# A change to a kernel

A Trainium2 kernel in Tile. Each change is traced through the code before it is run; then its result is given, and at the end why.

## The inputs

From the reference program:

~~~python
kernel_name = 'mk_flamingo_gated_d1_seqx_r4_d8d570'
~~~

The reference program's inputs, by name, type and shape:

~~~text
x: float32 [32, 256, 256]
ctx_1024: float32 [32, 77, 256]
mask_BxS2_if0: int32 [32, 77]
g_xattn: float32 [1]
g_ffn: float32 [1]
L0_xattn_W: float32 [256, 256]
L0_xattn_b: float32 [256]
L0_ffn_w_in: float32 [1024, 256]
L0_ffn_w_out: float32 [256, 512]
L0_ffn_w1: float32 [1024, 256]
L0_ffn_w2: float32 [8, 256, 512]
L0_ffn_wg: float32 [2, 256]
L0_ffn_we: float32 [8, 256]
L0_ffn_gb: float32 [2]
L0_ffn_eb: float32 [8]
~~~

## The kernel

This version passes the check below. Parts that the changes do not touch are left out, as marked.

~~~python
from contextlib import ExitStack
import concourse.bass as bass
import concourse.tile as tile
from concourse import mybir
from concourse._compat import with_exitstack
from concourse.masks import make_identity
F32 = mybir.dt.float32
I32 = mybir.dt.int32
AF = mybir.ActivationFunctionType
ALU = mybir.AluOpType
AX = mybir.AxisListType
P = 128
D = 256
NC_ = D // P
NH = 16
DH = D // NH
HB = P // DH
RG = 4
CH = 5
PR = 32 // DH
HW = 2
HID = 512
NM = HID // P
NE = 8
NG = 2
EPG = NE // NG
PAIRS = [(a, b) for a in range(EPG) for b in range(a + 1, EPG)]
NP = len(PAIRS)
NB = NG * NP
REC = HID + D + 4
BB = 2
EPS = 1e-5
AHEAD = 4
MASKED = -1.0e30
ALL_MASKED = -1.0e29
@with_exitstack
def kernel_body(
    ctx: ExitStack,
    tc: tile.TileContext,
    x: bass.AP,
    vd: bass.AP,
    kbd: bass.AP,
    mask: bass.AP,
    g_xattn: bass.AP,
    g_ffn: bass.AP,
    wT: bass.AP,
    b_o: bass.AP,
    w_inT: bass.AP,
    w1T: bass.AP,
    w_outT: bass.AP,
    w2T: bass.AP,
    wrT: bass.AP,
    b_r: bass.AP,
    bk: bass.AP,
    out: bass.AP,
):
    nc = tc.nc
    NBLK, SK = mask.shape[0], mask.shape[2]
    CR = vd.shape[1]
    PK = PR * SK
    TB = x.shape[0] // NBLK
    NT = TB // P
    QT = NT // BB
    NR = NG + NE
    NTOK = x.shape[0]
    LAG = NB * (P - 1) // P
    cpool = ctx.enter_context(tc.tile_pool(name="const", bufs=1))
    p1 = ctx.enter_context(tc.tile_pool(name="p1", bufs=1))
    p2 = ctx.enter_context(tc.tile_pool(name="p2", bufs=2))
    p3 = ctx.enter_context(tc.tile_pool(name="p3", bufs=3))
    p4 = ctx.enter_context(tc.tile_pool(name="p4", bufs=4))
    p5 = ctx.enter_context(tc.tile_pool(name="p5", bufs=5))
    ps_sc = ctx.enter_context(tc.tile_pool(name="ps_sc", bufs=1, space=bass.MemoryType.PSUM))
    ps = ctx.enter_context(tc.tile_pool(name="ps", bufs=4, space=bass.MemoryType.PSUM))
    def bank(name):
        return ps.tile([P, 512], F32, tag="ps", name=name)
    REG = NTOK + P
    EMPTY = NB // 2 * REG
    rows = tc.dram_tile([EMPTY + P, REC], F32, name="rows")
    puts = {}
    def put(ins, i):
        ins = ins.ins
        for group in ("put", "get"):
            tc.declare_no_dep(ins, group=group, reason="every record has rows of its own")
        tc.add_to_no_dep_group("put", ins)
        puts.setdefault(i, []).append(ins)
    def get(ins, i):
        ins = ins.ins
        needs = [p for k, v in puts.items() if k <= i for p in v]
        for p in needs:
            tc.add_manual_dep(
                ins, p.name,
                mybir.DependencyInfo(mybir.DependencyClass.Sync, mybir.DependencyReason.DATA),
                reason="its rows are among these",
            )
        tc.declare_no_dep(ins, group="put", keep=needs, reason="its rows were full before")
        tc.add_to_no_dep_group("get", ins)
    def done_with(ins):
        ins = ins.ins
        tc.declare_no_dep(ins, group="out", reason="every token has one row of out")
        tc.add_to_no_dep_group("out", ins)
    x_v = x.rearrange("(n t p) d -> n p t d", p=P, t=NT)
    def load(i):
        s = {"i": i}
        s["x"] = p2.tile([P, NT, D], F32, tag="x", name=f"x_{i}")
        for t in range(NT):
            nc.sync.dma_start(s["x"][:, t, :], x_v[i][:, t, :])
        s["kbd"] = p2.tile([P, BB, NC_, PR, SK], F32, tag="kbd", name=f"kbd_{i}")
        nc.sync.dma_start(s["kbd"].rearrange("p b c h k -> p b (c h k)"), kbd[i])
        s["mi"] = p2.tile([P, BB, SK], I32, tag="mi", name=f"mi_{i}")
        nc.sync.dma_start(s["mi"], mask[i].partition_broadcast(P))
        s["va"] = p2.tile([CR, BB, HW, CH, 2 * PR, DH], F32, tag="va", name=f"va_{i}")
        nc.sync.dma_start(s["va"].rearrange("p b w c a d -> p b (w c a d)"), vd[i])
        return s
    tgx = cpool.tile([P, 1], F32, tag="tgx", name="tgx")
    tgf = cpool.tile([P, 1], F32, tag="tgf", name="tgf")
    bo = cpool.tile([P, D], F32, tag="bo", name="bo")
    rb = cpool.tile([P, NR], F32, tag="rb", name="rb")
    wo_sb = cpool.tile([P, NC_, D], F32, tag="wo_sb", name="wo_sb")
    wr_sb = cpool.tile([P, NC_, P // NT], F32, tag="wr_sb", name="wr_sb")
    win_sb = cpool.tile([P, NC_, 2 * HID], F32, tag="win_sb", name="win_sb")
    w1_sb = cpool.tile([P, NC_, 2 * HID], F32, tag="w1_sb", name="w1_sb")
    wout_sb = cpool.tile([P, NM, D], F32, tag="wout_sb", name="wout_sb")
    w2_sb = cpool.tile([P, NM, NE * D], F32, tag="w2_sb", name="w2_sb")
    bks = cpool.tile([P, 5, NB], F32, tag="bks", name="bks")
    nc.scalar.dma_start(tgx, g_xattn.partition_broadcast(P))
    nc.scalar.dma_start(tgf, g_ffn.partition_broadcast(P))
    nc.scalar.dma_start(bo, b_o.partition_broadcast(P))
    nc.scalar.activation(tgx, tgx, AF.Tanh)
# ... lines 130 to 144 left out
    above = cpool.tile([P, P], F32, tag="above", name="above")
# ... lines 146 to 150 left out
    ones = cpool.tile([P, P], F32, tag="ones", name="ones")
    nc.gpsimd.memset(ones, 1.0)
    tok = cpool.tile([P, NTOK // P], I32, tag="tok", name="tok")
    nc.gpsimd.iota(tok, pattern=[[P, NTOK // P]], base=0, channel_multiplier=1)
    prow = cpool.tile([P, 1], F32, tag="prow", name="prow")
# ... lines 156 to 158 left out
    MAXS = LAG + NT + NB - 1
    slot = cpool.tile([P, MAXS], F32, tag="slot", name="slot")
    nc.gpsimd.iota(
        slot, pattern=[[1, MAXS]], base=0, channel_multiplier=0, allow_small_or_imprecise_dtypes=True
    )
    unit = cpool.tile([P, NB], F32, tag="unit", name="unit")
    nc.gpsimd.memset(unit, 1.0)
    cnt0 = p2.tile([P, NB], F32, tag="cnt", name="cnt_init")
    nc.gpsimd.memset(cnt0, 0.0)
    done0 = p2.tile([P, NB], F32, tag="done", name="done_init")
    nc.gpsimd.memset(done0, 0.0)
    none = cpool.tile([P, REC], F32, tag="none", name="none")
# ... lines 171 to 174 left out
    ident = cpool.tile([P, P], F32, tag="ident", name="ident")
    make_identity(nc, ident)
    nhalf = cpool.tile([P, NT], F32, tag="nhalf", name="nhalf")
    nc.gpsimd.memset(nhalf, -0.5)
    cmask = cpool.tile([P, QT, SK], F32, tag="cmask", name="cmask")
# ... lines 180 to 185 left out
    for k in range(2):
        ws = cpool.tile([P, NH, SK + 1], F32, tag=f"ws{k}", name=f"ws{k}")
        nc.gpsimd.memset(ws[:, :, SK : SK + 1], ALL_MASKED)
        wss.append(ws)
    low = cpool.tile([P, EPG, EPG], F32, tag="low", name="low")
# ... lines 191 to 195 left out
    def stats(st, src, t):
        bn = p3.tile([P, 6], F32, tag="bn", name="bn")
        nc.vector.bn_stats(bn, src)
        nc.vector.bn_aggr(st[:, t, :], bn)
    def rstd_of(var, name):
        n = var.shape[-1]
        ve = p3.tile([P, n], F32, tag=f"ve{n}", name=f"ve_{name}")
        nc.vector.tensor_scalar_add(ve, var, EPS)
        rs = p3.tile([P, n], F32, tag=f"rs{n}", name=f"rs_{name}")
        nc.gpsimd.tensor_tensor(rs, ve, nhalf[:, :n], ALU.pow)
        return rs
    def norm(src, mean, rs):
        xn = p3.tile([P, D], F32, tag="xn", name="xn")
        nc.vector.tensor_scalar(xn, src, mean, rs, ALU.subtract, ALU.mult)
        return xn
    def turn(tiles, dst, t):
        n = len(tiles)
        pt = bank("pt")[:, : NC_ * n * P]
        for c in range(NC_):
            for k, xn in enumerate(tiles):
                nc.tensor.transpose(
                    pt[:, (c * n + k) * P : (c * n + k + 1) * P], xn[:, c * P : (c + 1) * P], ident
                )
        nc.scalar.copy(
            dst[:, :, t * P : (t + n) * P], pt.rearrange("p (c q) -> p c q", c=NC_)
        )
    def first_stats(s, t):
        if t == 0:
            s["st"] = p2.tile([P, NT, 2], F32, tag="st", name=f"st_{s['i']}")
        stats(s["st"], s["x"][:, t, :], t)
        if t + 1 == NT:
            s["rs"] = rstd_of(s["st"][:, :, 1], f"a{s['i']}")
    def bias(s):
        i = s["i"]
        pad = p1.tile([P, BB, SK], F32, tag="pad", name=f"pad_{i}")
        nc.vector.tensor_scalar(pad, s["mi"], 1.0, MASKED, ALU.is_equal, ALU.mult)
        s["mb"] = p2.tile([P, BB, QT, SK], F32, tag="mb", name=f"mb_{i}")
        for b in range(BB):
            nc.vector.tensor_tensor(
                s["mb"][:, b], cmask, pad[:, b].unsqueeze(1).to_broadcast([P, QT, SK]), ALU.add
            )
    def normed(s, t):
        s["xq"] = [
            norm(s["x"][:, k, :], s["st"][:, k, 0:1], s["rs"][:, k : k + 1]) for k in (t, t + 1)
        ]
        for k in (t, t + 1):
            nc.gpsimd.tensor_tensor(s["x"][:, k, :], s["x"][:, k, :], bo, ALU.add)
    def queries(s, t):
        if t == 0:
            s["qT"] = p1.tile([P, NC_, TB], F32, tag="qT", name=f"qT_{s['i']}")
        turn(s.pop("xq"), s["qT"], t)
    def scores(s, t):
        i, b = s["i"], t // QT
        sc = ps_sc.tile([P, RG, 512], F32, tag="sc", name=f"sc_{i}_{t}")
        for c in range(NC_):
            for g in range(RG):
                rows_ = slice(g * 32, (g + 1) * 32)
                nc.tensor.matmul(
                    sc[:, g, c * PK : (c + 1) * PK],
                    lhsT=s["qT"][rows_, c, t * P : (t + 1) * P],
                    rhs=s["kbd"][rows_, b, c].rearrange("p h k -> p (h k)"),
                    start=True,
                    stop=True,
                )
        s["sc", t] = sc
    def masked(s, t):
        ws = wss[(s["i"] * NT + t) % len(wss)]
        nc.vector.tensor_tensor(
            ws[:, :, :SK].rearrange("p (g h) k -> p g h k", g=RG),
            s.pop(("sc", t))[:, :, : NC_ * PK].rearrange("p g (h k) -> p g h k", k=SK),
            s["mb"][:, t // QT, t % QT, :].unsqueeze(1).unsqueeze(1)
            .to_broadcast([P, RG, NH // RG, SK]),
            ALU.add,
        )
        s["ws", t] = ws
    def largest(s, t):
        i = s["i"]
        mx = p2.tile([P, NH], F32, tag="mx", name=f"mx_{i}_{t}")
        nc.vector.tensor_reduce(mx, s["ws", t], AX.X, ALU.max)
        nc.vector.tensor_scalar_mul(mx, mx, -(DH**-0.5))
        s["mx", t] = mx
        s["pr", t] = p2.tile([P, NH, SK], F32, tag="pr", name=f"pr_{i}_{t}")
        s["rc", t] = p2.tile([P, NH], F32, tag="rc", name=f"rc_{i}_{t}")
    def exps(s, t, heads):
        for h in heads:
            nc.scalar.activation(
                s["pr", t][:, h, :], s["ws", t][:, h, :SK], AF.Exp,
                bias=s["mx", t][:, h : h + 1], scale=DH**-0.5,
                accum_out=s["rc", t][:, h : h + 1],
            )
    def divided(s, t):
        pr, rc = s["pr", t], s.pop(("rc", t))
        nc.vector.reciprocal(rc, rc)
        nc.vector.tensor_tensor(
            pr, pr, rc.unsqueeze(2).to_broadcast([P, NH, SK]), ALU.mult
        )
    def transposed(s, t):
        i = s["i"]
        pr = s.pop(("pr", t)).rearrange("p h k -> p (h k)")
        aT = p2.tile([CR, HW * CH, P], F32, tag="aT", name=f"aT_{i}_{t}")
        for r0 in range(0, HW * CH, 4):
            n = min(4, HW * CH - r0)
            pt = bank(f"ptr_{i}_{t}_{r0}")
            for r in range(r0, r0 + n):
                row = r // CH * HB * SK + min(r % CH * CR, HB * SK - CR)
                nc.tensor.transpose(
                    pt[:CR, (r - r0) * P : (r - r0 + 1) * P], pr[:, row : row + CR], ident
                )
            nc.scalar.copy(
                aT[:, r0 : r0 + n, :].rearrange("k r q -> k (r q)"), pt[:CR, : n * P]
            )
        s["aT", t] = aT
    parts = sorted(
        (k - (q * PK // CR), q, k)
        for q in range(HB // PR)
        for k in range(CH)
        if k * CR < (q + 1) * PK and (k + 1) * CR > q * PK
    )
    def weighted(s, t):
        i, b = s["i"], t // QT
        vT = bank(f"vT_{i}_{t}")
        aT = s.pop(("aT", t))
        for w in range(HW):
            for n, q, k in parts:
                at = (q - k * CR // PK) * PR
                nc.tensor.matmul(
                    vT[q * PR * DH : (q + 1) * PR * DH, w * P : (w + 1) * P],
                    lhsT=s["va"][:, b, w, k, at : at + PR, :].rearrange("p a d -> p (a d)"),
                    rhs=aT[:, w * CH + k, :],
                    start=(n == 0),
                    stop=(k + 1) * CR >= (q + 1) * PK,
                    tile_position=(0, q * PR * DH),
                )
        oT = p2.tile([P, D], F32, tag="oT", name=f"oT_{i}_{t}")
        nc.scalar.copy(oT, vT[:, :D])
        s["oT", t] = oT
    def o_proj(s, t):
        i = s["i"]
        oT = s.pop(("oT", t))
        po = bank(f"po_{i}_{t}")
        for w in range(HW):
            nc.tensor.matmul(
                po[:, :D],
                lhsT=oT[:, w * P : (w + 1) * P],
                rhs=wo_sb[:, w, :],
                start=(w == 0),
                stop=(w == HW - 1),
            )
        s["po", t] = po
    def residual(s, t):
        i = s["i"]
        if t == 0:
            s["x1"] = p2.tile([P, NT, D], F32, tag="x1", name=f"x1_{i}")
            s["st2"] = p2.tile([P, NT, 2], F32, tag="st2", name=f"st2_{i}")
        x1 = s["x1"][:, t, :]
        nc.vector.scalar_tensor_tensor(
            x1, s.pop(("po", t))[:, :D], tgx, s["x"][:, t, :], ALU.mult, ALU.add
        )
        st2 = s["st2"]
        stats(st2, x1, t)
        s["rs2", t] = rstd_of(st2[:, t, 1:2], f"f{i}_{t}")
    def normed2(s, t):
        s["xn", t] = norm(s["x1"][:, t, :], s["st2"][:, t, 0:1], s.pop(("rs2", t)))
    def keep(s, t):
        if t == 0:
            s["xT"] = p2.tile([P, NC_, TB], F32, tag="xT", name=f"xT_{s['i']}")
        turn([s.pop(("xn", t))], s["xT"], t)
    def logits(s):
        i = s["i"]
        RW = P // NT
        plT = bank(f"plT_{i}")
        for c in range(NC_):
            for t in range(NT):
                nc.tensor.matmul(
                    plT[t * RW : (t + 1) * RW, :P],
                    lhsT=wr_sb[:, c, :],
                    rhs=s["xT"][:, c, t * P : (t + 1) * P],
                    start=(c == 0),
                    stop=(c == NC_ - 1),
                    tile_position=(0, t * RW),
                )
        lT = p2.tile([P, P], F32, tag="lT", name=f"lT_{i}")
        nc.scalar.copy(lT, plT[:, :P])
        s["lT"] = lT
    def choice(s):
        i = s["i"]
        RW = P // NT
        pl = bank(f"pl_{i}")
        nc.tensor.transpose(pl[:, :P], s.pop("lT"), ident)
        yield
        def small(tag, *shape):
            return p2.tile([P, NT, *shape], F32, tag=tag, name=f"{tag}_{i}")
        V = nc.vector
        lg = small("lg", NR)
        V.tensor_tensor(
            lg,
            pl[:, :P].rearrange("p (t r) -> p t r", r=RW)[:, :, :NR],
            rb.unsqueeze(1).to_broadcast([P, NT, NR]),
            ALU.add,
        )
        V.tensor_scalar_max(lg, lg, -3.0e38)
# ... lines 397 to 470 left out
        V.tensor_reduce(s["wab"], wt, AX.X, ALU.add)
    def places(s):
        V = nc.vector
# ... lines 474 to 481 left out
        pos = p2.tile([P, NT, NB], F32, tag="pos", name=f"pos_{i}")
        for t in range(NT):
            V.tensor_tensor(pos[:, t, :], rank[:, t, :], state["cnt"], ALU.add)
            cnt = p2.tile([P, NB], F32, tag="cnt", name=f"cnt_{i}_{t}")
# ... lines 486 to 492 left out
        posf = p2.tile([P, NT, 1], F32, tag="posf", name=f"posf_{i}")
        V.tensor_reduce(posf, pos, AX.X, ALU.add)
        s["pos"] = p2.tile([P, NT, 1], I32, tag="posi", name=f"posi_{i}")
        V.tensor_copy(s["pos"], posf)
    def listing(out_, name, i, n, total, last):
        V = nc.vector
        def small(tag, *shape, dt=F32):
            pool = p2 if tag == "item" else p1
            return pool.tile([P, *shape], dt, tag=f"{tag}{n}", name=f"{tag}_{name}")
# ... lines 502 to 512 left out
        before = small("before", NB)
# ... lines 514 to 526 left out
        at = small("at", n, NB)
# ... lines 528 to 532 left out
        def take(j, values):
            V.tensor_tensor(other, mine, values, ALU.mult)
            V.tensor_reduce(got[:, :, j : j + 1], other, AX.X, ALU.add)
# ... lines 536 to 547 left out
        if last:
# ... lines 549 to 553 left out
            V.tensor_tensor(end, to, end, ALU.is_ge)
            V.tensor_tensor(to, to, bks[:, 3, :], ALU.mult)
            V.tensor_tensor(to, to, bks[:, 0, :], ALU.add)
            V.scalar_tensor_tensor(to, end, float(NB * REG), to, ALU.mult, ALU.add)
            toi = small("toi", NB, dt=I32)
            V.tensor_copy(toi, to)
            for b in range(NB):
                put(nc.gpsimd.indirect_dma_start(
                    out=rows,
                    out_offset=bass.IndirectOffsetOnAxis(ap=toi[:, b : b + 1], axis=0),
                    in_=none,
                    in_offset=None,
                    bounds_check=EMPTY - 1,
                    oob_is_err=False,
                ), -1)
        if not last:
            add = small("add", NB)
            V.tensor_reduce(add, mine.rearrange("p s b -> p b s"), AX.X, ALU.add)
            done = p2.tile([P, NB], F32, tag="done", name=f"done_{name}")
            V.tensor_tensor(done, state["done"], add, ALU.add)
            state["done"] = done
        out_.extend((f"{name}_{k}", item, k, i) for k in range(n))
    def dense(s):
        i = s["i"]
        s["g"] = p1.tile([P, NM, TB], F32, tag="gT", name=f"gT_{i}")
        for m in range(NM):
            ab = []
            for half in range(2):
                ab.append(bank(f"ph_{i}_{m}_{half}"))
                f0 = half * HID + m * P
                for c in range(NC_):
                    nc.tensor.matmul(
                        ab[half][:, :TB],
                        lhsT=win_sb[:, c, f0 : f0 + P],
                        rhs=s["xT"][:, c, :],
                        start=(c == 0),
                        stop=(c == NC_ - 1),
                    )
                yield True
                if half == 0:
                    sa = p2.tile([P, TB], F32, tag="sa", name=f"sa_{i}_{m}")
                    nc.scalar.activation(sa, ab[0][:, :TB], AF.Tanh, scale=0.5)
                else:
                    nc.vector.scalar_tensor_tensor(
                        sa, sa, 1.0, ab[0][:, :TB], ALU.add, ALU.mult
                    )
                    nc.vector.tensor_tensor(s["g"][:, m, :], sa, ab[1][:, :TB], ALU.mult)
                yield
        for t in range(NT):
            ab = []
            for half in range(2):
                ab.append(bank(f"pr_{i}_{t}_{half}"))
                for c in range(NC_):
                    nc.tensor.matmul(
                        ab[half],
                        lhsT=s["xT"][:, c, t * P : (t + 1) * P],
                        rhs=w1_sb[:, c, half * HID : (half + 1) * HID],
                        start=(c == 0),
                        stop=(c == NC_ - 1),
                    )
                yield True
                if half == 0:
                    sa = p2.tile([P, HID], F32, tag="sa", name=f"sr_{i}_{t}")
                    nc.scalar.activation(sa, ab[0], AF.Tanh, scale=0.5)
                    rec = p3.tile([P, REC], F32, tag="rec", name=f"rec_{i}_{t}")
                    nc.gpsimd.tensor_copy(rec[:, HID + D : HID + D + 2], s["wab"][:, t, :])
                    nc.gpsimd.tensor_copy(
                        rec[:, HID + D + 2 : HID + D + 3].bitcast(I32),
                        tok[:, i * NT + t : i * NT + t + 1],
                    )
                    nc.gpsimd.memset(rec[:, HID + D + 3 : REC], 0.0)
                else:
                    nc.vector.scalar_tensor_tensor(sa, sa, 1.0, ab[0], ALU.add, ALU.mult)
                    nc.vector.tensor_tensor(rec[:, 0:HID], sa, ab[1], ALU.mult)
                yield
            py = bank(f"pys_{i}_{t}")
            for m in range(NM):
                nc.tensor.matmul(
                    py[:, :D],
                    lhsT=s["g"][:, m, t * P : (t + 1) * P],
                    rhs=wout_sb[:, m, :],
                    start=(m == 0),
                    stop=(m == NM - 1),
                )
            yield True
            nc.vector.scalar_tensor_tensor(
                rec[:, HID : HID + D], py[:, :D], tgf, s["x1"][:, t, :], ALU.mult, ALU.add
            )
            put(nc.gpsimd.indirect_dma_start(
                out=rows,
                out_offset=bass.IndirectOffsetOnAxis(ap=s["pos"][:, t, :], axis=0),
                in_=rec,
                in_offset=None,
            ), i)
            yield
    def pair_tile(one):
        name, item, k, i = one
        r = p5.tile([P, REC], F32, tag="r", name=f"r_{name}")
        first = nc.sync.value_load(item[0:1, k, 0:1], min_val=0, max_val=EMPTY)
        get(nc.sync.dma_start(r, rows[bass.ds(first, P), :]), i)
        yield
        e_at = [
            nc.tensor.value_load(item[0:1, k, 1 + j : 2 + j], min_val=0, max_val=(NE - 1) * D)
            for j in range(2)
        ]
        yield
        ids = r[:, HID + D + 2 : HID + D + 3].bitcast(I32)
        pt = bank(f"hp_{name}")
        for m in range(NM):
            nc.tensor.transpose(pt[:, m * P : (m + 1) * P], r[:, m * P : (m + 1) * P], ident)
        hT = p2.tile([P, NM, P], F32, tag="hT", name=f"hT_{name}")
        nc.scalar.copy(hT.rearrange("p m q -> p (m q)"), pt)
        yield
        py = bank(f"py_{name}")
        for j in range(2):
            for m in range(NM):
                nc.tensor.matmul(
                    py[:, j * D : (j + 1) * D],
                    lhsT=hT[:, m, :],
                    rhs=w2_sb[:, m, bass.ds(e_at[j], D)],
                    start=(m == 0),
                    stop=(m == NM - 1),
                )
            yield
        acc = p3.tile([P, D], F32, tag="acc", name=f"acc_{name}")
        src = r[:, HID : HID + D]
        for j in range(2):
            nc.vector.scalar_tensor_tensor(
                acc,
                py[:, j * D : (j + 1) * D],
                r[:, HID + D + j : HID + D + j + 1],
                src,
                ALU.mult,
                ALU.add,
            )
            src = acc
        done_with(nc.gpsimd.indirect_dma_start(
            out=out,
            out_offset=bass.IndirectOffsetOnAxis(ap=ids, axis=0),
            in_=acc,
            in_offset=None,
            bounds_check=NTOK - 1,
            oob_is_err=False,
        ))
    def pair_tiles(gens):
        if gens:
            next(gens[0])
        for k, g in enumerate(gens):
            if k + AHEAD < len(gens):
                next(gens[k + AHEAD])
            if k + 1 < len(gens):
                next(gens[k + 1])
            next(g)
            yield True
            yield
            next(g)
            yield True
            next(g, None)
            if k + 2 < len(gens):
                next(gens[k + 2])
            yield
    def units(s, queue):
        gens = [pair_tile(k) for k in queue]
        for k, half in enumerate(dense(s)):
            if k == 4 * NM:
                for g in gens[:AHEAD]:
                    next(g)
            if k + 1 == 4 * NM + 6 * NT:
                for g in gens[:2]:
                    next(g)
            yield half
        yield from pair_tiles(gens)
    lens, begins, n_done = [0], [0], 0
    for i in range(NBLK):
        begins.append(begins[-1] + 2 * NM + 3 * NT + 2 * lens[i])
        n = max(NT * (i + 1) - LAG - n_done, 0) if i + 1 < NBLK else 0
        lens.append(n)
        n_done += n
    n_rest = NBLK * NT + NB - 1 - n_done
    events = []
    def at(place, fn, pe=False):
        events.append((place + 0.5 * pe, len(events), fn))
    def steps(gen, *places_, pe=()):
        for k, place in enumerate(places_):
            at(place, lambda: next(gen, None), pe=k in pe)
    blocks, queues, rest = {0: first, 1: second}, {0: []}, []
    def tile_events(b, t, e):
        at(e, lambda: scores(blocks[b], t), pe=True)
        at(e + 1, lambda: masked(blocks[b], t))
        at(e + 2, lambda: largest(blocks[b], t))
        for k in range(4):
            at(e + 3 + k / 2, lambda k=k: exps(blocks[b], t, range(k * 4, k * 4 + 4)))
        at(e + 5.2, lambda: divided(blocks[b], t))
        at(e + 8, lambda: transposed(blocks[b], t), pe=True)
        at(e + 10, lambda: weighted(blocks[b], t), pe=True)
        at(e + 11, lambda: o_proj(blocks[b], t), pe=True)
        at(e + 12, lambda: residual(blocks[b], t))
        at(e + 14, lambda: normed2(blocks[b], t))
        at(e + 15, lambda: keep(blocks[b], t), pe=True)
    def start_choice(b):
        blocks[b]["choice"] = choice(blocks[b])
        next(blocks[b]["choice"])
    def start_places(b):
        blocks[b]["places"] = places(blocks[b])
        next(blocks[b]["places"])
    def start_listing(b):
        s, last = blocks[b], b + 1 == NBLK
        queues[b + 1] = []
        s["listing"] = listing(
            rest if last else queues[b + 1], "last" if last else f"q{b}",
            NBLK if last else b, n_rest if last else lens[b + 1], s["cnt"], last,
        )
    def go(b, what):
        next(blocks[b][what], None)
    for b in range(NBLK):
        e = begins[b]
        gap = 3 if b < 2 else (e - begins[b - 1]) / NT
        s0 = e - 17 - (NT - 1) * gap
        if b >= 2:
            at(begins[b - 2] - 3, lambda b=b: blocks.update({b: load(b)}))
        for t in range(NT):
            at(s0 - 9 + t, lambda b=b, t=t: first_stats(blocks[b], t))
        at(s0 - 5, lambda b=b: bias(blocks[b]))
        for k, t in enumerate(range(0, NT, 2)):
            at(s0 - 4 + 2 * k, lambda b=b, t=t: normed(blocks[b], t))
            at(s0 - 4 + 2 * k, lambda b=b, t=t: queries(blocks[b], t), pe=True)
        for t in range(NT):
            tile_events(b, t, s0 + t * gap)
        at(e - 1, lambda b=b: logits(blocks[b]), pe=True)
        at(e, lambda b=b: start_choice(b), pe=True)
        for k in (1, 2, 3.5):
            at(e + k, lambda b=b: go(b, "choice"))
        at(e + 4, lambda b=b: start_places(b), pe=True)
        for k in (5, 6):
            at(e + k, lambda b=b: go(b, "places"))
        if b + 1 == NBLK or lens[b + 1]:
            at(e + 7, lambda b=b: start_listing(b))
            for k in range(5):
                at(e + 7 + k, lambda b=b: go(b, "listing"))
    events.sort(key=lambda v: v[:2])
    def due(place):
        while events and events[0][0] <= place:
            events.pop(0)[2]()
    with tc.manual_schedule(
        engines={
# ... lines 799 to 801 left out
    ):
        due(-0.5)
        now = 0
        for b in range(NBLK):
            for half in units(blocks[b], queues.get(b, [])):
                if half:
                    due(now)
                else:
                    due(now + 0.5)
                    now += 1
        assert not events
        gens = [pair_tile(k) for k in rest]
        for g in gens[:AHEAD]:
# ... lines 815 to 817 left out
        for _ in pair_tiles(gens):
# ... lines 819 to 822 left out
):
# ... lines 824 to 828 left out
    B, SQ, _ = x.shape
    SK = ctx.shape[1]
    NBLK = B // BB
    grouped = ctx.reshape(NBLK, BB, SK, D)
    heads = [
        c * HB + g * PR + a
        for w in range(HW) for g in (2 * w, 2 * w + 1) for c in range(NC_) for a in range(PR)
    ]
    CR = -(-HB * SK // CH)
# ... lines 838 to 879 left out
    for name, a in ins.items():
        a = np.ascontiguousarray(a)
        arrays[f"in_{name}"] = a
        args.append(
            nc.dram_tensor(f"in_{name}", a.shape, mybir.dt.from_np(a.dtype), kind="ExternalInput").ap()
        )
    res = nc.dram_tensor("out_0", (B * SQ, D), F32, kind="ExternalOutput").ap()
# ... lines 887 to 891 left out
~~~

## The check

Each version is built for the chip and then run in the instruction-level simulator with its race detector on. The run must end, and the outputs must be finite and agree with the reference within bounds. A version can fail by a data race, a semaphore race, a deadlock, NaN or inf, wrong values, a read of memory that it has not written, or a refusal by the build. The simulator fills memory that was never written with NaN and refuses most reads of bytes that still belong to an earlier tile. Tile gives a tile its slot at its first write; tiles of one tag take their slots in the order in which the code first writes them, while other ready work may be reordered; a deadlock over slots is found when the kernel is built. The race detector takes semaphore waits and drains, with what follows from them, as order. Queue order serves between TensorE's matmuls and transposes, except in the row-tile case below; on another engine it does not order a compute instruction's write after an earlier compute instruction's read, whatever the distance. It also counts as data races, when nothing orders them, two engines on one PSUM bank and 32-partition quadrant, reads included; two matmuls from different row tiles of one tiling mode into one bank and quadrant; and two Pool instructions in which different Q7 cores both read or both write the same 16 partitions, the cores being counted from each operand's start partition. A wait on an engine's compute instruction covers its earlier compute instructions. Most reads of SBUF or PSUM bytes last written under another tensor's name are refused, padding included.

## Change 1, to the kernel above

~~~diff
--- before.py
+++ after.py
@@ -33,6 +33,30 @@
 AHEAD = 4
 MASKED = -1.0e30
 ALL_MASKED = -1.0e29
+PLACES = {
+    "s0": (11, 17, 17, 17, 17, 17),
+    "gap": (3, 3, 5, 5, 5.5, 7),
+    "stats": (-9, -9, -9, -9, -9, -9), "stats_gap": (1, 1, 1, 1, 1, 1),
+    "bias": (-5, -5, -5, -5, -5, -5),
+    "normed": (-4, -4, -4, -4, -4, -4), "normed_gap": (2, 2, 2, 2, 2, 2),
+    "queries": (-4, -4, -4, -4, -4, -4), "queries_copy": (0, 0, 0, 0, 0, 0),
+    "scores": (0, 0, 0, 0, 0, 0),
+    "masked": (1, 1, 1, 1, 1, 1), "largest": (2, 2, 2, 2, 2, 2),
+    "exps": (3, 3, 3, 3, 3, 3), "exps_gap": (0.5, 0.5, 0.5, 0.5, 0.5, 0.5),
+    "divided": (5.2, 5.2, 5.2, 5.2, 5.2, 5.2),
+    "transposed": (8, 8, 8, 8, 8, 8), "aT": (0, 0, 0, 0, 0, 0),
+    "weighted": (10, 10, 10, 10, 10, 10), "oT": (0, 0, 0, 0, 0, 0),
+    "o_proj": (11, 11, 11, 11, 11, 11),
+    "residual": (12, 12, 12, 12, 12, 12), "stats2": (12, 12, 12, 12, 12, 12),
+    "normed2": (14, 14, 14, 14, 14, 14),
+    "keep": (15, 15, 15, 15, 15, 15), "xT": (0, 0, 0, 0, 0, 0),
+    "logits": (11, -1, -1, -1, -1, -1), "lT": (0, 0, 0, 0, 0, 0),
+    "choice": (12, 0, 0, 0, 0, 0), "choice1": (13, 1, 1, 1, 1, 1), "choice2": (14, 2, 2, 2, 2, 2),
+    "choice3": (14.5, 3.5, 3.5, 3.5, 3.5, 3.5),
+    "places": (15, 4, 4, 4, 4, 4), "places1": (16, 5, 5, 5, 5, 5), "places2": (16, 6, 6, 6, 6, 6),
+    "listing": (7, 7, 7, 7, 7, 7), "listing_gap": (1, 1, 1, 1, 1, 1),
+    "load": (3, 3, 1, 3, 3, 3),
+}
 @with_exitstack
 def kernel_body(
     ctx: ExitStack,
@@ -102,7 +126,7 @@
     x_v = x.rearrange("(n t p) d -> n p t d", p=P, t=NT)
     def load(i):
         s = {"i": i}
-        s["x"] = p2.tile([P, NT, D], F32, tag="x", name=f"x_{i}")
+        s["x"] = p3.tile([P, NT, D], F32, tag="x", name=f"x_{i}")
         for t in range(NT):
             nc.sync.dma_start(s["x"][:, t, :], x_v[i][:, t, :])
         s["kbd"] = p2.tile([P, BB, NC_, PR, SK], F32, tag="kbd", name=f"kbd_{i}")
@@ -216,7 +240,7 @@
                 nc.tensor.transpose(
                     pt[:, (c * n + k) * P : (c * n + k + 1) * P], xn[:, c * P : (c + 1) * P], ident
                 )
-        nc.scalar.copy(
+        return lambda: nc.scalar.copy(
             dst[:, :, t * P : (t + n) * P], pt.rearrange("p (c q) -> p c q", c=NC_)
         )
     def first_stats(s, t):
@@ -243,9 +267,10 @@
     def queries(s, t):
         if t == 0:
             s["qT"] = p1.tile([P, NC_, TB], F32, tag="qT", name=f"qT_{s['i']}")
-        turn(s.pop("xq"), s["qT"], t)
+        s["qT", t] = turn(s.pop("xq"), s["qT"], t)
     def scores(s, t):
         i, b = s["i"], t // QT
+        assert ("qT", t // 2 * 2) not in s
         sc = ps_sc.tile([P, RG, 512], F32, tag="sc", name=f"sc_{i}_{t}")
         for c in range(NC_):
             for g in range(RG):
@@ -277,6 +302,7 @@
         s["pr", t] = p2.tile([P, NH, SK], F32, tag="pr", name=f"pr_{i}_{t}")
         s["rc", t] = p2.tile([P, NH], F32, tag="rc", name=f"rc_{i}_{t}")
     def exps(s, t, heads):
+        s["exps", t] = s.get(("exps", t), 0) + len(heads)
         for h in heads:
             nc.scalar.activation(
                 s["pr", t][:, h, :], s["ws", t][:, h, :SK], AF.Exp,
@@ -285,12 +311,14 @@
             )
     def divided(s, t):
         pr, rc = s["pr", t], s.pop(("rc", t))
+        assert s.pop(("exps", t)) == NH
         nc.vector.reciprocal(rc, rc)
         nc.vector.tensor_tensor(
             pr, pr, rc.unsqueeze(2).to_broadcast([P, NH, SK]), ALU.mult
         )
     def transposed(s, t):
         i = s["i"]
+        assert ("rc", t) not in s
         pr = s.pop(("pr", t)).rearrange("p h k -> p (h k)")
         aT = p2.tile([CR, HW * CH, P], F32, tag="aT", name=f"aT_{i}_{t}")
         for r0 in range(0, HW * CH, 4):
@@ -301,7 +329,7 @@
                 nc.tensor.transpose(
                     pt[:CR, (r - r0) * P : (r - r0 + 1) * P], pr[:, row : row + CR], ident
                 )
-            nc.scalar.copy(
+            s["aTc", t, r0 // 4] = lambda r0=r0, n=n, pt=pt: nc.scalar.copy(
                 aT[:, r0 : r0 + n, :].rearrange("k r q -> k (r q)"), pt[:CR, : n * P]
             )
         s["aT", t] = aT
@@ -315,6 +343,7 @@
         i, b = s["i"], t // QT
         vT = bank(f"vT_{i}_{t}")
         aT = s.pop(("aT", t))
+        assert not any(("aTc", t, k) in s for k in range(3))
         for w in range(HW):
             for n, q, k in parts:
                 at = (q - k * CR // PK) * PR
@@ -326,8 +355,10 @@
                     stop=(k + 1) * CR >= (q + 1) * PK,
                     tile_position=(0, q * PR * DH),
                 )
-        oT = p2.tile([P, D], F32, tag="oT", name=f"oT_{i}_{t}")
-        nc.scalar.copy(oT, vT[:, :D])
+        s["vT", t] = vT
+    def gathered(s, t):
+        oT = p2.tile([P, D], F32, tag="oT", name=f"oT_{s['i']}_{t}")
+        nc.scalar.copy(oT, s.pop(("vT", t))[:, :D])
         s["oT", t] = oT
     def o_proj(s, t):
         i = s["i"]
@@ -348,22 +379,26 @@
             s["x1"] = p2.tile([P, NT, D], F32, tag="x1", name=f"x1_{i}")
             s["st2"] = p2.tile([P, NT, 2], F32, tag="st2", name=f"st2_{i}")
         x1 = s["x1"][:, t, :]
+        s["res", t] = True
         nc.vector.scalar_tensor_tensor(
             x1, s.pop(("po", t))[:, :D], tgx, s["x"][:, t, :], ALU.mult, ALU.add
         )
+    def stats2(s, t):
         st2 = s["st2"]
-        stats(st2, x1, t)
+        assert s.pop(("res", t))
+        stats(st2, s["x1"][:, t, :], t)
         s["rs2", t] = rstd_of(st2[:, t, 1:2], f"f{i}_{t}")
     def normed2(s, t):
         s["xn", t] = norm(s["x1"][:, t, :], s["st2"][:, t, 0:1], s.pop(("rs2", t)))
     def keep(s, t):
         if t == 0:
             s["xT"] = p2.tile([P, NC_, TB], F32, tag="xT", name=f"xT_{s['i']}")
-        turn([s.pop(("xn", t))], s["xT"], t)
+        s["xT", t] = turn([s.pop(("xn", t))], s["xT"], t)
     def logits(s):
         i = s["i"]
         RW = P // NT
         plT = bank(f"plT_{i}")
+        assert len(s["kept"]) == NT
         for c in range(NC_):
             for t in range(NT):
                 nc.tensor.matmul(
@@ -374,8 +409,10 @@
                     stop=(c == NC_ - 1),
                     tile_position=(0, t * RW),
                 )
-        lT = p2.tile([P, P], F32, tag="lT", name=f"lT_{i}")
-        nc.scalar.copy(lT, plT[:, :P])
+        s["plT"] = plT
+    def turned(s):
+        lT = p2.tile([P, P], F32, tag="lT", name=f"lT_{s['i']}")
+        nc.scalar.copy(lT, s.pop("plT")[:, :P])
         s["lT"] = lT
     def choice(s):
         i = s["i"]
@@ -573,79 +610,103 @@
             V.tensor_tensor(done, state["done"], add, ALU.add)
             state["done"] = done
         out_.extend((f"{name}_{k}", item, k, i) for k in range(n))
-    def dense(s):
+    def shared(s, t0, n):
         i = s["i"]
-        s["g"] = p1.tile([P, NM, TB], F32, tag="gT", name=f"gT_{i}")
+        if t0 == 0:
+            s["g"] = p1.tile([P, NM, TB], F32, tag="gT", name=f"gT_{i}")
+        assert s["kept"] >= set(range(t0, t0 + n))
+        cols = slice(t0 * P, (t0 + n) * P)
         for m in range(NM):
             ab = []
             for half in range(2):
-                ab.append(bank(f"ph_{i}_{m}_{half}"))
+                ab.append(bank(f"ph_{i}_{m}_{half}_{t0}"))
                 f0 = half * HID + m * P
                 for c in range(NC_):
                     nc.tensor.matmul(
-                        ab[half][:, :TB],
+                        ab[half][:, : n * P],
                         lhsT=win_sb[:, c, f0 : f0 + P],
-                        rhs=s["xT"][:, c, :],
+                        rhs=s["xT"][:, c, cols],
                         start=(c == 0),
                         stop=(c == NC_ - 1),
                     )
+                if n < NT and half == 0:
+                    continue
                 yield True
-                if half == 0:
-                    sa = p2.tile([P, TB], F32, tag="sa", name=f"sa_{i}_{m}")
-                    nc.scalar.activation(sa, ab[0][:, :TB], AF.Tanh, scale=0.5)
-                else:
+                if half == 0 or n < NT:
+                    sa = p2.tile([P, TB], F32, tag="sa", name=f"sa_{i}_{m}_{t0}")[:, : n * P]
+                    nc.scalar.activation(sa, ab[0][:, : n * P], AF.Tanh, scale=0.5)
+                if half == 1:
                     nc.vector.scalar_tensor_tensor(
-                        sa, sa, 1.0, ab[0][:, :TB], ALU.add, ALU.mult
+                        sa, sa, 1.0, ab[0][:, : n * P], ALU.add, ALU.mult
                     )
-                    nc.vector.tensor_tensor(s["g"][:, m, :], sa, ab[1][:, :TB], ALU.mult)
+                    nc.vector.tensor_tensor(s["g"][:, m, cols], sa, ab[1][:, : n * P], ALU.mult)
                 yield
-        for t in range(NT):
-            ab = []
-            for half in range(2):
-                ab.append(bank(f"pr_{i}_{t}_{half}"))
-                for c in range(NC_):
-                    nc.tensor.matmul(
-                        ab[half],
-                        lhsT=s["xT"][:, c, t * P : (t + 1) * P],
-                        rhs=w1_sb[:, c, half * HID : (half + 1) * HID],
-                        start=(c == 0),
-                        stop=(c == NC_ - 1),
-                    )
-                yield True
-                if half == 0:
-                    sa = p2.tile([P, HID], F32, tag="sa", name=f"sr_{i}_{t}")
-                    nc.scalar.activation(sa, ab[0], AF.Tanh, scale=0.5)
-                    rec = p3.tile([P, REC], F32, tag="rec", name=f"rec_{i}_{t}")
-                    nc.gpsimd.tensor_copy(rec[:, HID + D : HID + D + 2], s["wab"][:, t, :])
-                    nc.gpsimd.tensor_copy(
-                        rec[:, HID + D + 2 : HID + D + 3].bitcast(I32),
-                        tok[:, i * NT + t : i * NT + t + 1],
-                    )
-                    nc.gpsimd.memset(rec[:, HID + D + 3 : REC], 0.0)
-                else:
-                    nc.vector.scalar_tensor_tensor(sa, sa, 1.0, ab[0], ALU.add, ALU.mult)
-                    nc.vector.tensor_tensor(rec[:, 0:HID], sa, ab[1], ALU.mult)
-                yield
-            py = bank(f"pys_{i}_{t}")
-            for m in range(NM):
+    def routed(s, t):
+        i = s["i"]
+        assert t in s["kept"]
+        ab = []
+        for half in range(2):
+            ab.append(bank(f"pr_{i}_{t}_{half}"))
+            for c in range(NC_):
                 nc.tensor.matmul(
-                    py[:, :D],
-                    lhsT=s["g"][:, m, t * P : (t + 1) * P],
-                    rhs=wout_sb[:, m, :],
-                    start=(m == 0),
-                    stop=(m == NM - 1),
+                    ab[half],
+                    lhsT=s["xT"][:, c, t * P : (t + 1) * P],
+                    rhs=w1_sb[:, c, half * HID : (half + 1) * HID],
+                    start=(c == 0),
+                    stop=(c == NC_ - 1),
                 )
             yield True
-            nc.vector.scalar_tensor_tensor(
-                rec[:, HID : HID + D], py[:, :D], tgf, s["x1"][:, t, :], ALU.mult, ALU.add
-            )
-            put(nc.gpsimd.indirect_dma_start(
-                out=rows,
-                out_offset=bass.IndirectOffsetOnAxis(ap=s["pos"][:, t, :], axis=0),
-                in_=rec,
-                in_offset=None,
-            ), i)
+            if half == 0:
+                sa = p2.tile([P, HID], F32, tag="sa", name=f"sr_{i}_{t}")
+                nc.scalar.activation(sa, ab[0], AF.Tanh, scale=0.5)
+            else:
+                rec = p4.tile([P, REC], F32, tag="rec", name=f"rec_{i}_{t}")
+                s["rec", t] = rec
+                nc.vector.scalar_tensor_tensor(sa, sa, 1.0, ab[0], ALU.add, ALU.mult)
+                nc.vector.tensor_tensor(rec[:, 0:HID], sa, ab[1], ALU.mult)
             yield
+    def sums(s, t):
+        i = s["i"]
+        rec = s.pop(("rec", t))
+        py = bank(f"pys_{i}_{t}")
+        for m in range(NM):
+            nc.tensor.matmul(
+                py[:, :D],
+                lhsT=s["g"][:, m, t * P : (t + 1) * P],
+                rhs=wout_sb[:, m, :],
+                start=(m == 0),
+                stop=(m == NM - 1),
+            )
+        yield True
+        nc.gpsimd.tensor_copy(rec[:, HID + D : HID + D + 2], s["wab"][:, t, :])
+        nc.gpsimd.tensor_copy(
+            rec[:, HID + D + 2 : HID + D + 3].bitcast(I32),
+            tok[:, i * NT + t : i * NT + t + 1],
+        )
+        nc.gpsimd.memset(rec[:, HID + D + 3 : REC], 0.0)
+        nc.vector.scalar_tensor_tensor(
+            rec[:, HID : HID + D], py[:, :D], tgf, s["x1"][:, t, :], ALU.mult, ALU.add
+        )
+        put(nc.gpsimd.indirect_dma_start(
+            out=rows,
+            out_offset=bass.IndirectOffsetOnAxis(ap=s["pos"][:, t, :], axis=0),
+            in_=rec,
+            in_offset=None,
+        ), i)
+        yield
+    def dense(s):
+        if s["i"] == 0:
+            for t0 in range(0, NT, QT):
+                yield from shared(s, t0, QT)
+                for t in range(t0, t0 + QT):
+                    yield from routed(s, t)
+            for t in range(NT):
+                yield from sums(s, t)
+            return
+        yield from shared(s, 0, NT)
+        for t in range(NT):
+            yield from routed(s, t)
+            yield from sums(s, t)
     def pair_tile(one):
         name, item, k, i = one
         r = p5.tile([P, REC], F32, tag="r", name=f"r_{name}")
@@ -714,6 +775,7 @@
             yield
     def units(s, queue):
         gens = [pair_tile(k) for k in queue]
+        assert len(queue) == lens[s["i"]]
         for k, half in enumerate(dense(s)):
             if k == 4 * NM:
                 for g in gens[:AHEAD]:
@@ -737,19 +799,37 @@
         for k, place in enumerate(places_):
             at(place, lambda: next(gen, None), pe=k in pe)
     blocks, queues, rest = {0: first, 1: second}, {0: []}, []
+    def place(b, what):
+        return PLACES[what][min(b, 5)]
     def tile_events(b, t, e):
-        at(e, lambda: scores(blocks[b], t), pe=True)
-        at(e + 1, lambda: masked(blocks[b], t))
-        at(e + 2, lambda: largest(blocks[b], t))
+        def p(what):
+            return e + place(b, what)
+        at(p("scores"), lambda: scores(blocks[b], t), pe=True)
+        at(p("masked"), lambda: masked(blocks[b], t))
+        at(p("largest"), lambda: largest(blocks[b], t))
         for k in range(4):
-            at(e + 3 + k / 2, lambda k=k: exps(blocks[b], t, range(k * 4, k * 4 + 4)))
-        at(e + 5.2, lambda: divided(blocks[b], t))
-        at(e + 8, lambda: transposed(blocks[b], t), pe=True)
-        at(e + 10, lambda: weighted(blocks[b], t), pe=True)
-        at(e + 11, lambda: o_proj(blocks[b], t), pe=True)
-        at(e + 12, lambda: residual(blocks[b], t))
-        at(e + 14, lambda: normed2(blocks[b], t))
-        at(e + 15, lambda: keep(blocks[b], t), pe=True)
+            at(
+                p("exps") + k * place(b, "exps_gap"),
+                lambda k=k: exps(blocks[b], t, range(k * 4, k * 4 + 4)),
+            )
+        at(p("divided"), lambda: divided(blocks[b], t))
+        at(p("transposed"), lambda: transposed(blocks[b], t), pe=True)
+        for k in range(3):
+            at(
+                p("transposed") + 0.5 + place(b, "aT"),
+                lambda k=k: blocks[b].pop(("aTc", t, k))(),
+            )
+        at(p("weighted"), lambda: weighted(blocks[b], t), pe=True)
+        at(p("weighted") + 0.5 + place(b, "oT"), lambda: gathered(blocks[b], t))
+        at(p("o_proj"), lambda: o_proj(blocks[b], t), pe=True)
+        at(p("residual"), lambda: residual(blocks[b], t))
+        at(p("stats2"), lambda: stats2(blocks[b], t))
+        at(p("normed2"), lambda: normed2(blocks[b], t))
+        at(p("keep"), lambda: keep(blocks[b], t), pe=True)
+        at(p("keep") + 0.5 + place(b, "xT"), lambda: kept(b, t))
+    def kept(b, t):
+        blocks[b].pop(("xT", t))()
+        blocks[b].setdefault("kept", set()).add(t)
     def start_choice(b):
         blocks[b]["choice"] = choice(blocks[b])
         next(blocks[b]["choice"])
@@ -767,29 +847,32 @@
         next(blocks[b][what], None)
     for b in range(NBLK):
         e = begins[b]
-        gap = 3 if b < 2 else (e - begins[b - 1]) / NT
-        s0 = e - 17 - (NT - 1) * gap
+        gap = place(b, "gap")
+        s0 = e - place(b, "s0") - (NT - 1) * gap
         if b >= 2:
-            at(begins[b - 2] - 3, lambda b=b: blocks.update({b: load(b)}))
+            at(begins[b - 2] - place(b, "load"), lambda b=b: blocks.update({b: load(b)}))
         for t in range(NT):
-            at(s0 - 9 + t, lambda b=b, t=t: first_stats(blocks[b], t))
-        at(s0 - 5, lambda b=b: bias(blocks[b]))
+            at(s0 + place(b, "stats") + t * place(b, "stats_gap"), lambda b=b, t=t: first_stats(blocks[b], t))
+        at(s0 + place(b, "bias"), lambda b=b: bias(blocks[b]))
         for k, t in enumerate(range(0, NT, 2)):
-            at(s0 - 4 + 2 * k, lambda b=b, t=t: normed(blocks[b], t))
-            at(s0 - 4 + 2 * k, lambda b=b, t=t: queries(blocks[b], t), pe=True)
+            at(s0 + place(b, "normed") + k * place(b, "normed_gap"), lambda b=b, t=t: normed(blocks[b], t))
+            q = s0 + place(b, "queries") + k * place(b, "normed_gap")
+            at(q, lambda b=b, t=t: queries(blocks[b], t), pe=True)
+            at(q + 0.5 + place(b, "queries_copy"), lambda b=b, t=t: blocks[b].pop(("qT", t))())
         for t in range(NT):
             tile_events(b, t, s0 + t * gap)
-        at(e - 1, lambda b=b: logits(blocks[b]), pe=True)
-        at(e, lambda b=b: start_choice(b), pe=True)
-        for k in (1, 2, 3.5):
-            at(e + k, lambda b=b: go(b, "choice"))
-        at(e + 4, lambda b=b: start_places(b), pe=True)
-        for k in (5, 6):
-            at(e + k, lambda b=b: go(b, "places"))
+        at(e + place(b, "logits"), lambda b=b: logits(blocks[b]), pe=True)
+        at(e + place(b, "logits") + 0.5 + place(b, "lT"), lambda b=b: turned(blocks[b]))
+        at(e + place(b, "choice"), lambda b=b: start_choice(b), pe=True)
+        for k in range(1, 4):
+            at(e + place(b, f"choice{k}"), lambda b=b: go(b, "choice"))
+        at(e + place(b, "places"), lambda b=b: start_places(b), pe=True)
+        for k in range(1, 3):
+            at(e + place(b, f"places{k}"), lambda b=b: go(b, "places"))
         if b + 1 == NBLK or lens[b + 1]:
-            at(e + 7, lambda b=b: start_listing(b))
+            at(e + place(b, "listing"), lambda b=b: start_listing(b))
             for k in range(5):
-                at(e + 7 + k, lambda b=b: go(b, "listing"))
+                at(e + place(b, "listing") + k * place(b, "listing_gap"), lambda b=b: go(b, "listing"))
     events.sort(key=lambda v: v[:2])
     def due(place):
         while events and events[0][0] <= place:
~~~

### Trace

1. Hunks in order.
 - `PLACES` is a table of event places per block.
 - `load`: `x` moves from `p2` to `p3`.
 - `turn` returns its copy as a lambda; `queries` and `keep` store it.
 - `scores`, `divided`, `transposed`, `weighted` and `logits` gain asserts. The `aT`, `oT` and `lT` copies become separate events.
 - `residual` is split into `residual` and `stats2`.
 - `dense` becomes `shared`, `routed` and `sums`, with another order for block 0. `rec` moves from `p3` to `p4`, and its Pool writes move into `sums`.
 - `units` gains an assert, and the event loop reads `PLACES`.

2. Constants. `ab[half][:, :TB]` fits a 512-column bank and `lT` holds NT groups, consistent with NT=4, TB=512, QT=2. NB=12, LAG=12*127//128=11. `lens` = 0,0,0,1,4,4,... and `begins` = 0,20,40,60,82,110,138. The old gap (e-begins[b-1])/4 gives 5, 5, 5.5, 7 for b=2,3,4,5, which matches the table. Only block 0 (s0 = 0-11-9 = -20, formerly -26) and the load of block 2 really move.

3. Unit count of block 0. `shared` with n=2 skips half 0's yields by `continue`, so 4 units per call and 8 in all. `routed` gives 8 and `sums` 4, total 20 = 2*NM+3*NT. Units 0-3 are shared(0), 4-7 routed 0 and 1, 8-11 shared(2), 12-15 routed 2 and 3, 16-19 sums. Other blocks yield 16+24 = 40 times, so the `k == 4 * NM` and `4 * NM + 6 * NT` marks still hold.

4. Is xT read before it is written? Block 0 tiles sit at e=-20,-17,-14,-11, and `kept` at e+15.5 = -4.5,-1.5,1.5,4.5. `shared(s,0,2)` runs after `due(-0.5)`, so {0,1} are present. `shared(s,2,2)` at unit 8 has all four. Logits come at 11.5 with four kept. For b>=1 the last `kept` is e-1.5 and logits e-0.5. The asserts hold.

5. Block 0 routing. `turned` is at 11.5, appended after `logits`; `start_choice` 12.5; steps 13, 14, 14.5; `start_places` 15.5; both later steps at 16. Unit 16 issues the py matmuls, then `yield True` runs `due(16)`, and only then does `sums` read `s["wab"]` and `s["pos"]`. Three calls advance `places`, as before. The bodies of `choice` and `places` are partly left out; their step order is unchanged. `lens[1]` is 0, so block 0 has no listing.

6. Deferred copies. Is anything slipped between producer and copy? All offsets are 0, and each pair has equal place and adjacent sequence numbers. The alteration in `transposed` is one of code order: the transposes into three banks are written before the three ScalarE copies. At 5.5, o_proj of block 1 tile 0 holds `po`, then tile 1 needs three: 4 banks. At worst `ab[0]` and `ab[1]` of routed 0 are still held beside these, and the second or third bank's transposes then wait for a slot. The first copy reads only the first bank and is not behind anything that needs the second or third, so this wait has no cycle.

7. PSUM in block 0. `shared` holds two `ph` banks until its elementwise work. At 12.5: `ab[0]`, `pl`, and a `pt` freed at once. Unit 13 adds `ab[1]`, then `due(13)` reads `pl`. At 16: py plus whatever `places` holds, where the passing order had ab[0] and ab[1] beside it. Columns 256 and up of the `ph` banks are not written and not read.

8. qT has one slot. Block 1's first copy is at -9.5; block 0's last scores are at -10.5. Block 2: 4.5 against 3.5. Block 3: 24.5 against 23.5. Block 4: 45 against 43.5. Every new tile comes after the last read.

9. Load of block 2 at place -1. `first_stats` of block 2 is also at 8-9 = -1, but `load` has the earlier sequence number. x_0 is still read by residual at -11+12 = 1; `p3` gives x_2 a slot of its own. x_3 loads at 17, after x_0's last read. kbd_0 is last read at -10.5 and mi_0 at -25.

10. The same load writes va_2, and va_0 is last read by `weighted` of block 0 tile 3 at -0.5, later in the code. Does that close a cycle? The va_2 DMA is the last one of `load` on SP. Tile makes it wait for va_0's release. That `weighted` needs aT, which comes from ScalarE and TensorE work, and va_0, already loaded; it needs nothing behind va_2 on SP. x_2 precedes va_2 on the queue, so the VectorE statistics go on. It is a stall only, provided scheduling is per engine; the lines of `manual_schedule` that name the engines are left out. Later loads: va_3 at 17 against 13.5, va_4 at 37 against 33.5, va_5 at 57 against 53.5.

11. Other slots. gT_0 is read through unit 19 and gT_1 begins at 20. Four `rec` tiles are open in block 0 (units 5, 7, 13, 15) in four slots; rec_1_0 is first written at unit 29. x1_2 starts at 20, x1_0 ends in unit 19. xT_2 starts at 23.5, xT_0 ends at unit 15. `pr`: the tile two later is first written at e+9, after e+8.5. xn: at place 4 one from tile 3 plus two new ones make three, all freed at 4.5 on TensorE.

12. `rec` bytes. VectorE writes 0:HID, and HID:HID+D in `sums`; Pool writes the last four columns before the put on its own queue, and Tile adds waits for the DMA. All 772 columns are written, so NaN does not reach `rows`. The Pool writes all start at partition 0, hence the same core split.

13. `stats2` uses `f"f{i}_{t}"` without assigning `i`. Is it a NameError? `for i in range(NBLK)` in `kernel_body` binds `i` before the events run, so the closure finds NBLK-1. Names of `ve` and `rs` repeat across blocks, but `bn` and `xn` repeat theirs too and tags decide slots. Values are unaffected.

14. `place(b, what)` against the parameter `place` in `at` and `due`: the shadowing stays local. `kept` is defined before its lambdas run. Exps total 4*4 = 16 before `divided` at e+5.2.

15. Space. `x` grows by 4096 bytes and `rec` by 3088 bytes per partition, 7 KiB together. Many small tiles are not printed, so the total cannot be formed. The visible large tiles come to somewhat under 200 KiB against about 208 KiB in the Trainium skill's SBUF size table, so some risk remains.

16. Dependencies on `rows`: pair tiles first appear in block 3, after every put of blocks 0 to 2 is in `puts`, so `get` still keeps them all.

17. Weighing. No certain fault was found. The riskiest new access is the va_2 DMA issued before the last read of va_0; `weighted` depends on nothing after it on SP, which closes it. Remaining risks are a build refusal for space and a slot deadlock in the manual schedule. The forecast is a pass.

Verdict before the run: it passes the check (chance of passing: 78 in 100).

### Result

The version passed the check.

## Why change 1 passed

A near version deadlocked:

~~~text
DeadlockException: Deadlock detected!
Tile x_2_506 (needed by I-507, InstDMACopy from kernel.py::131) is waiting for a slot of tag 'x' of pool 'p2' (bufs=2); all of that tag's slots are held by x_0_100, x_1_119.
Tile pr_1_1_577 (needed by I-613, InstActivation from kernel.py::305) is waiting for a slot of tag 'pr' of pool 'p2' (bufs=2); all of that tag's slots are held by pr_0_3_416, pr_1_0_475.
Tile ptr_0_3_4_633 (needed by I-634, InstMatmult from kernel.py::325) is waiting for a slot of tag 'ps' of pool 'ps' (bufs=4); all of that tag's slots are held by ph_0_0_0_0_605, ph_0_0_1_0_608, po_0_2_624, ptr_0_3_0_628.
[cut]
~~~

From that version to this one (the hunks that bear on the fault; 12 others are left out):

~~~diff
--- before.py
+++ after.py
@@ -35,5 +35,5 @@
 ALL_MASKED = -1.0e29
 PLACES = {
-    "s0": (8, 17, 17, 17, 17, 17),
+    "s0": (11, 17, 17, 17, 17, 17),
     "gap": (3, 3, 5, 5, 5.5, 7),
     "stats": (-9, -9, -9, -9, -9, -9), "stats_gap": (1, 1, 1, 1, 1, 1),
@@ -56,5 +56,5 @@
     "places": (15, 4, 4, 4, 4, 4), "places1": (16, 5, 5, 5, 5, 5), "places2": (16, 6, 6, 6, 6, 6),
     "listing": (7, 7, 7, 7, 7, 7), "listing_gap": (1, 1, 1, 1, 1, 1),
-    "load": (3, 3, 3, 3, 3, 3),
+    "load": (3, 3, 1, 3, 3, 3),
 }
 @with_exitstack
@@ -127,5 +127,5 @@
     def load(i):
         s = {"i": i}
-        s["x"] = p2.tile([P, NT, D], F32, tag="x", name=f"x_{i}")
+        s["x"] = p3.tile([P, NT, D], F32, tag="x", name=f"x_{i}")
         for t in range(NT):
             nc.sync.dma_start(s["x"][:, t, :], x_v[i][:, t, :])
~~~

Slot order decides this case. Under the manual schedule, an engine stopped on a slot must not stand ahead of the work that frees it.

In the near version block 0 starts at -17. Tile 3's transposes then fall at 0.5, after the first exps of block 1 tile 1 at 0. I-613 waits for `pr`, held by `pr_0_3_416`. Its transposes reach `ptr_0_3_4_633` and find all four banks held. The two `ph` tiles need the Tanh, and `ptr_0_3_0_628` its copy, both behind I-613 on ScalarE. `po_0_2_624` needs a residual behind VectorE work that waits for that Tanh. With `"s0": (11,` those transposes fall at -2.5, before 0.

The message shows the held slots; the engine order is read from the code. It also lists `x_2_506`, a likely second cycle. Block 2's first statistics at -1 wait for x_2, x_2 waits for x_0, and x_0's residuals at 1 and 4 stand behind those statistics on VectorE. Here the last residual is still at 1, so `p3.tile` for `x` breaks that cycle. The original kernel held with two slots because its last residual, at -5, preceded the load at -3. Each edit alone was not run. Tile finds the deadlock while building, so no program reaches a chip.

The trace in hindsight. The forecast was right. Step 9 decided the `x` risk: block 0's last residual is at 1, block 2's statistics are at -1, and a third slot separates them. Step 11's "first written at e+9, after e+8.5" covers `pr` at gap 3. Across the blocks in question the margin is wider, 0 against -2.5. Step 6 saw that `transposed` needs three banks, but did not link that to a `pr` wait on ScalarE. Step 17 named va_2 as riskiest, though the near run points to `x`, `pr` and the PSUM banks. The pass settles the open space total of step 15 and the slot deadlock doubt of step 17. Step 10 rested on left-out engine lines of `manual_schedule`, and step 5 partly on left-out `choice` and `places`.

To carry over. When event places move in a manually ordered Tile kernel, compare for each tag the place of a tile's first write with the last read of the tile whose slot it takes. Then check that no engine waits on that slot ahead of work that frees it, PSUM banks included.
